# A change to a kernel

A Trainium2 kernel in Tile for eight cores. Each change is traced through the code before it is run; then its result is given, and at the end why.

## The inputs

From the reference program:

~~~python
kernel_name = 'mk_flamingo_gated_d1_seqx_r8_35eb1a'
~~~

The reference program's inputs, by name, type and shape, before any split over the cores:

~~~text
x: bfloat16 [32, 128, 128]
ctx_1024: bfloat16 [32, 128, 128]
g_xattn: bfloat16 [1]
g_ffn: bfloat16 [1]
L0_ffn_in_proj_w: bfloat16 [384, 128]
L0_ffn_in_proj_b: bfloat16 [384]
L0_ffn_out_proj_w: bfloat16 [128, 128]
L0_ffn_out_proj_b: bfloat16 [128]
L0_ffn_gate_w: bfloat16 [8, 128]
L0_ffn_gate_b: bfloat16 [8]
L0_ffn_expert_w: bfloat16 [8, 128, 128]
L0_ffn_expert_b: bfloat16 [8, 128]
L0_ffn_ln1_w: bfloat16 [128]
L0_ffn_ln1_b: bfloat16 [128]
L0_ffn_ln2_w: bfloat16 [128]
L0_ffn_ln2_b: bfloat16 [128]
~~~

## The kernel

This version passes the check below. Lines that stand in the diff are not repeated here, as marked.

~~~python
import numpy as np
import ml_dtypes
import concourse.bass as bass
from concourse import mybir
AF = mybir.ActivationFunctionType
ALU = mybir.AluOpType
BF = mybir.dt.bfloat16
F32 = mybir.dt.float32
SCALE = 8.0 ** -0.5
EPS = 1e-5
def input_shard_spec():
    ax = ("core_a", "core_b", "hbm")
    return {"x": (ax, None, None), "ctx_1024": (ax, None, None)}
def _tables():
    t = np.arange(128)
    ident = np.eye(128)
    hm = ((t[:, None] // 8) % 4 == np.arange(4)[None, :]).astype(np.float64)
    head_mask = np.repeat(hm, 128, axis=1)
    mask = np.where(t[:, None] <= t[None, :], 0.0, -1e30)
    inv = 1.0 / 10000.0 ** (np.arange(0, 8, 2) / 8.0)
    ang = t[:, None] * inv[None, :]
    cos = np.tile(np.repeat(np.cos(ang), 2, axis=1), (1, 16))
    sin = np.tile(np.repeat(np.sin(ang), 2, axis=1) * np.tile([1.0, -1.0], 4)[None, :], (1, 16))
    cen = ident - 1.0 / 128.0
    tie = np.zeros((128, 8))
    tie[1] = -np.arange(8) * 2.0 ** -18
    a = np.concatenate([ident, head_mask], axis=1)
    b = np.concatenate([mask, cos, sin, cen, tie], axis=1)
    return a.astype(ml_dtypes.bfloat16), b.astype(ml_dtypes.bfloat16)
def bc(ap, axis, n):
    a = ap.unsqueeze(axis)
# ... lines 32 to 219 stand in the diff
        ln1f = sb([128, 2], F32, name="ln1f")
        wgi = sb([128, 136], name="wgi")
# ... lines 222 to 354 stand in the diff
~~~

## The check

Each version is built for the chip and then run in the instruction-level simulator with its race detector on. The run must end, and the outputs must be finite and agree with the reference within bounds. A version can fail by a data race, a semaphore race, a deadlock, NaN or inf, wrong values, a read of memory that it has not written, or a refusal by the build. The simulator fills memory that was never written with NaN and refuses most reads of bytes that still belong to an earlier tile. Tile gives a tile its slot at its first write; tiles of one tag take their slots in the order in which the code first writes them, while other ready work may be reordered; a deadlock over slots is found when the kernel is built. The race detector takes semaphore waits and drains, with what follows from them, as order. Queue order serves between TensorE's matmuls and transposes, except in the row-tile case below; on another engine it does not order a compute instruction's write after an earlier compute instruction's read, whatever the distance. It also counts as data races, when nothing orders them, two engines on one PSUM bank and 32-partition quadrant, reads included; two matmuls from different row tiles of one tiling mode into one bank and quadrant; and two Pool instructions in which different Q7 cores both read or both write the same 16 partitions, the cores being counted from each operand's start partition. A wait on an engine's compute instruction covers its earlier compute instructions. Most reads of SBUF or PSUM bytes last written under another tensor's name are refused, padding included.

## Change 1, to the kernel above

~~~diff
--- before.py
+++ after.py
@@ -32,188 +32,272 @@
     s = list(a.shape)
     s[axis] = n
     return a.to_broadcast(s)
+class Plan:
+    OUT = {"PE": 200, "ACT": 110, "DVE": 110, "POOL": 130}
+    OWN = {"PE": 0, "ACT": 60, "DVE": 130, "POOL": 105}
+    def __init__(self, banks):
+        self.ops, self.wr, self.rd, self.banks = [], {}, {}, banks
+        self.holds = {}
+    def src(self, key, t):
+        self.ops.append(dict(alt=[], t=t, fn=None, deps=[], bias=0, al=[], keys=[]))
+        self.wr.setdefault(key, []).append(len(self.ops) - 1)
+    def op(self, alt, fn, rd=(), wr=(), al=(), bias=0):
+        deps = sorted({d for k in rd for d in self.wr[k]})
+        i = len(self.ops)
+        for tag, key in al:
+            self.holds[key] = tag
+        self.ops.append(dict(alt=alt, t=0, fn=fn, deps=deps, bias=bias, al=list(al), keys=list(rd) + list(wr)))
+        for k in wr:
+            self.wr.setdefault(k, []).append(i)
+        return i
+    def emit(self):
+        ops, n = self.ops, len(self.ops)
+        users = [[] for _ in ops]
+        for i, o in enumerate(ops):
+            for d in o["deps"]:
+                users[d].append(i)
+        tail = [0] * n
+        for i in range(n - 1, -1, -1):
+            o = ops[i]
+            c = min((a[1] for a in o["alt"]), default=0)
+            tail[i] = c + 110 + max((tail[u] for u in users[i]), default=0)
+        prio = [tail[i] + ops[i]["bias"] for i in range(n)]
+        last = {}
+        for i, o in enumerate(ops):
+            for k in o["keys"]:
+                if k in self.holds:
+                    last.setdefault(k, set()).add(i)
+        free = dict(self.banks)
+        eng_t = {"PE": 0, "ACT": 0, "DVE": 0, "POOL": 0}
+        end, who, left = [None] * n, [None] * n, set(range(n))
+        order, t, busy = [], 0, []
+        release = []
+        for i in list(left):
+            if not ops[i]["alt"]:
+                end[i], who[i] = ops[i]["t"], "DMA"
+                left.discard(i)
+        def ready_at(i, e):
+            r = 0
+            for d in ops[i]["deps"]:
+                if end[d] is None:
+                    return None
+                w = who[d]
+                r = max(r, end[d] + (0 if w == "DMA" else self.OWN[e] if w == e else self.OUT[w]))
+            return r
+        while left:
+            for rel in [x for x in release if x[0] <= t]:
+                free[rel[1]] += 1
+                release.remove(rel)
+            best = None
+            nxt = []
+            for i in left:
+                for e, c in ops[i]["alt"]:
+                    r = ready_at(i, e)
+                    if r is None:
+                        break
+                    if eng_t[e] > t or r > t:
+                        nxt.append(max(eng_t[e], r))
+                        continue
+                    if any(free[tag] <= 0 for tag, _ in ops[i]["al"]):
+                        continue
+                    key = (prio[i], -c)
+                    if best is None or key > best[0]:
+                        best = (key, i, e, c)
+            if best is None:
+                nxt += [x[0] for x in release]
+                t = min(x for x in nxt if x > t)
+                continue
+            _, i, e, c = best
+            end[i], who[i] = t + c, e
+            eng_t[e] = t + c
+            left.discard(i)
+            order.append((t, i, e))
+            for tag, _ in ops[i]["al"]:
+                free[tag] -= 1
+            for k in ops[i]["keys"]:
+                if k in last and i in last[k]:
+                    last[k].discard(i)
+                    if not last[k]:
+                        release.append((end[i] + self.OUT[e], self.holds[k]))
+        self.total = max(x for x in end)
+        self.log = [(t, e, i) for t, i, e in order]
+        for t, i, e in order:
+            ops[i]["fn"](e)
 def kernel(tc, ins, outs):
     nc = tc.nc
     pe, act, dve, pool = nc.tensor, nc.scalar, nc.vector, nc.gpsimd
+    ENG = {"PE": pe, "ACT": act, "DVE": dve, "POOL": pool}
     out = outs[0]
     ta, tb = _tables()
     ta = nc.inline_tensor(ta, name="tab_a")
     tb = nc.inline_tensor(tb, name="tab_b")
     with (
         tc.tile_pool(name="cst", bufs=1) as cst,
-        tc.tile_pool(name="wk", bufs=2) as wk,
         tc.tile_pool(name="ps_sc", bufs=2, space=bass.MemoryType.PSUM) as ps_sc,
         tc.tile_pool(name="ps_pv", bufs=1, space=bass.MemoryType.PSUM) as ps_pv,
         tc.tile_pool(name="ps_mm", bufs=3, space=bass.MemoryType.PSUM) as ps_mm,
+        tc.manual_schedule(),
     ):
         def sb(shape, dt=BF, name=None):
             return cst.tile(shape, dt, name=name)
         def mm(n, dt=F32, name=None):
-            t = ps_mm.tile([128, 256 if dt == F32 else 512], dt, name=name, tag="mm")
+            t = ps_mm.tile([128, 512 if dt == F32 else 1024], dt, name=name, tag="mm")
             return t[:, 0:n]
         def mm3(k, dt=F32, name=None):
             return mm(128 * k, dt, name).rearrange("p (k q) -> p k q", k=k)
         x_r = ins["x"][:, :, :].rearrange("b s d -> s b d")
         x_sb = sb([128, 4, 128], name="x_sb")
+        t1 = sb([128, 640], name="t1")
+        c_sb = sb([128, 4, 128], name="c_sb")
+        gg = sb([128, 2], name="gg")
+        win = sb([128, 3, 128], name="win")
+        t2 = sb([128, 520], name="t2")
         nc.sync.dma_start(out=x_sb[:, 0:1], in_=x_r[:, 0:1])
-        t1 = sb([128, 640], name="t1")
         nc.scalar.dma_start(out=t1[:], in_=ta[:, :])
-        c_sb = sb([128, 4, 128], name="c_sb")
         nc.sync.dma_start(out=c_sb[:], in_=ins["ctx_1024"][:, :, :].rearrange("b s d -> s b d"))
         nc.sync.dma_start(out=x_sb[:, 1:4], in_=x_r[:, 1:4])
-        gg = sb([128, 2], name="gg")
         nc.sync.dma_start(out=gg[:, 0:1], in_=ins["g_xattn"][:].partition_broadcast(128))
         nc.sync.dma_start(out=gg[:, 1:2], in_=ins["g_ffn"][:].partition_broadcast(128))
-        win = sb([128, 3, 128], name="win")
         nc.sync.dma_start(out=win[:], in_=ins["L0_ffn_in_proj_w"][:, :].rearrange("(k o) i -> o k i", k=3))
-        t2 = sb([128, 520], name="t2")
         nc.sync.dma_start(out=t2[:], in_=tb[:, :])
         ident = t1[:, 0:128]
         hmask = t1[:, 128:640].rearrange("p (j q) -> p j q", j=4)
         mask, cos, sin, cen = (t2[:, 128 * i:128 * i + 128] for i in range(4))
         tie = t2[:, 512:520]
         ones = sb([128, 128], name="ones")
+        mhalf = sb([128, 4], F32, name="mhalf")
+        warm = sb([128, 1], F32, name="warm")
+        dve.memset(mhalf[:], -0.5)
         dve.memset(ones[:], 1.0)
-        mhalf = sb([128, 4], F32, name="mhalf")
-        dve.memset(mhalf[:], -0.5)
-        warm = sb([128, 1], F32, name="warm")
         act.activation(warm[:], mhalf[:, 0:1], AF.Exp)
         va1 = sb([128, 4, 16, 9], name="va1")
         va2 = sb([128, 4, 16, 9], name="va2")
-        pool.memset(va1[:, :, :, 8], 1.0)
-        pool.memset(va2[:, :, :, 8], 1.0)
         bqp = sb([128, 128], name="bqp")
-        pool.memset(bqp[:], 0.0)
         bop = sb([128, 128], name="bop")
-        pool.memset(bop[:], 0.0)
         cbp = sb([128, 128], name="cbp")
-        pool.memset(cbp[:], 0.0)
         gbp = sb([128, 8], name="gbp")
-        pool.memset(gbp[:], 0.0)
         wg = sb([128, 128], name="wg")
-        pool.memset(wg[:], 0.0)
         zb1 = sb([128, 256], name="zb1")
-        pool.memset(zb1[:], 0.0)
+        gt = sb([128, 4, 128], name="gt")
+        for z in (bqp, gbp, wg, cbp):
+            pool.memset(z[:], 0.0)
+        dve.memset(va1[:, :, :, 8], 1.0)
+        wo = sb([128, 128], name="wo")
+        bvo = sb([128, 2], name="bvo")
+        ln1 = sb([128, 2], name="ln1")
+        wex = sb([128, 8, 128], name="wex")
+        bex = sb([8, 128], name="bex")
+        ln2 = sb([128, 2, 128], name="ln2")
         nc.sync.dma_start(out=bqp[0:1, :], in_=ins["L0_ffn_in_proj_b"][0:128].unsqueeze(0))
-        wo = sb([128, 128], name="wo")
         nc.sync.dma_start(out=wo[:], in_=ins["L0_ffn_out_proj_w"][:, :])
-        bvo = sb([128, 2], name="bvo")
         nc.sync.dma_start(out=bvo[:, 0:1], in_=ins["L0_ffn_in_proj_b"][256:384].unsqueeze(1))
         nc.sync.dma_start(out=bvo[:, 1:2], in_=ins["L0_ffn_out_proj_b"][:].unsqueeze(1))
-        ln1 = sb([128, 2], name="ln1")
         nc.sync.dma_start(out=ln1[:, 0:1], in_=ins["L0_ffn_ln1_w"][:].unsqueeze(1))
         nc.sync.dma_start(out=ln1[:, 1:2], in_=ins["L0_ffn_ln1_b"][:].unsqueeze(1))
         nc.sync.dma_start(out=wg[0:8, :], in_=ins["L0_ffn_gate_w"][:, :])
         nc.sync.dma_start(out=gbp[0:1, :], in_=ins["L0_ffn_gate_b"][:].unsqueeze(0))
-        wex = sb([128, 8, 128], name="wex")
         nc.sync.dma_start(out=wex[:], in_=ins["L0_ffn_expert_w"][:, :, :].rearrange("e f d -> f e d"))
-        bex = sb([8, 128], name="bex")
         nc.sync.dma_start(out=bex[:], in_=ins["L0_ffn_expert_b"][:, :])
         nc.sync.dma_start(out=cbp[8:9, :], in_=ins["L0_ffn_ln1_b"][:].unsqueeze(0))
-        ln2 = sb([128, 2, 128], name="ln2")
         nc.sync.dma_start(out=ln2[:, 0], in_=ins["L0_ffn_ln2_w"][:].partition_broadcast(128))
         nc.sync.dma_start(out=ln2[:, 1], in_=ins["L0_ffn_ln2_b"][:].partition_broadcast(128))
-        gt = [sb([128, 128], name=f"gt{i}") for i in range(2)]
-        for i in range(2):
-            pool.memset(gt[i][:], 0.0)
-            pool.memset(gt[i][:, 8:9], 1.0)
-        def rstd(var, n, tag):
-            ve = wk.tile([128, n], F32, name="ve", tag="ve" + tag)
-            pool.tensor_scalar(ve[:], var, EPS, 1.0, ALU.add, ALU.mult)
-            r = wk.tile([128, n], F32, name="rs", tag="rs" + tag)
-            pool.tensor_tensor(r[:], ve[:], mhalf[:, :n], ALU.pow)
-            return r
+        P = Plan({"sc": 2, "pv": 1, "mm": 3})
+        for k, t in dict(x0=2200, t1=3000, c=3800, x=4700, g=4500, win=5200, t2=6200, bqp=6500, wo=7000, bvo=8000, ln1=9000,
+                         wg=9300, gbp=9600, wex=10500, bex=11000, cb9=11300, ln2=12500).items():
+            P.src(k, t)
+        T = {}
+        def ev(e, dst, src):
+            (act.copy if e == "ACT" else ENG[e].tensor_copy)(dst, src)
+        def op(e, c, fn, rd=(), wr=(), al=(), b=None):
+            alt = [(e, c)] if isinstance(e, str) else list(zip(e, c))
+            P.op(alt, fn, rd, wr, al, 0 if b is None else BIAS[b])
+        BIAS = [6000, 4000, 2000, 0]
+        AD = ("ACT", "DVE")
+        for i, (z, v) in enumerate(((va2[:, :, :, 8], 1.0), (bop[:], 0.0), (zb1[:], 0.0))):
+            op("POOL", 300, lambda e, z=z, v=v: pool.memset(z, v), wr=[("va2", b) for b in range(4)] if i == 0 else ["bop0"] if i == 1 else ["zb1"])
+        def gt_init(e):
+            pool.memset(gt[:], 0.0)
+            pool.memset(gt[:, :, 8:9], 1.0)
+        op("POOL", 700, gt_init, wr=[("gt", b) for b in range(4)])
+        def rstd(key, var, n, b):
+            T[key] = sb([128, n], F32, name=f"r{len(T)}")
+            ve = sb([128, n], F32, name=f"ve{len(T)}")
+            def f(e):
+                pool.tensor_scalar(ve[:], var, EPS, 1.0, ALU.add, ALU.mult)
+                pool.tensor_tensor(T[key][:], ve[:], mhalf[:, :n], ALU.pow)
+            op("POOL", 760 if n == 1 else 1090, f, [("mv", key)], [key], b=b)
+        def stats(key, src, rd, cost, b):
+            s = sb([128, 6], F32, name=f"s{len(T)}")
+            m = sb([128, 2], F32, name=f"m{len(T)}")
+            T["m", key] = m
+            op("DVE", cost, lambda e: dve.bn_stats(s[:], src()), rd, [("st", key)], b=b)
+            op("DVE", 75, lambda e: dve.bn_aggr(m[:], s[:]), [("st", key)], [("mv", key)], b=b)
+        tg = sb([128, 2], F32, name="tg")
+        xn = sb([128, 4, 128], name="xn")
+        kT1 = sb([128, 4, 128], name="kT1")
+        qm1 = sb([128, 4, 4, 128], name="qm1")
+        op("ACT", 95, lambda e: act.activation(tg[:], gg[:], AF.Tanh), ["g"], ["tg"])
+        def kt_t(e):
+            T["kT1p"] = mm3(4, BF, "kT1p")
+            for b in range(4):
+                pe.transpose(T["kT1p"][:, b], c_sb[:, b], ident)
+        op("PE", 428, kt_t, ["t1", "c"], ["kT1p"], al=[("mm", "kT1p")], b=0)
+        op(AD, (520, 331), lambda e: ev(e, kT1[:], T["kT1p"]), ["kT1p"], ["kT1"], b=0)
         st = sb([128, 4, 6], F32, name="st")
         mv = sb([128, 4, 2], F32, name="mv")
-        xn = sb([128, 4, 128], name="xn")
-        kT1 = sb([128, 4, 128], name="kT1")
-        qm1 = [sb([128, 4, 128], name=f"qm1_{b}") for b in range(4)]
-        tg = sb([128, 2], F32, name="tg")
-        def q_prep(b, r):
-            dve.tensor_scalar(xn[:, b], x_sb[:, b], mv[:, b, 0:1], r, ALU.subtract, ALU.mult)
-            ps = mm(128, BF, "qp")
-            pe.transpose(ps, xn[:, b], ident)
-            dve.tensor_tensor(qm1[b][:], bc(ps, 1, 4), hmask, ALU.mult)
-        dve.bn_stats(st[:, 0], x_sb[:, 0])
-        dve.bn_aggr(mv[:, 0], st[:, 0])
-        r0 = rstd(mv[:, 0, 1:2], 1, "1")
-        ps = mm3(4, BF, "kT1p")
         for b in range(4):
-            pe.transpose(ps[:, b], c_sb[:, b], ident)
-        dve.tensor_copy(kT1[:], ps)
-        q_prep(0, r0[:])
-        act.activation(tg[:], gg[:], AF.Tanh)
+            op("DVE", 202, lambda e, b=b: dve.bn_stats(st[:, b], x_sb[:, b]), ["x0" if b == 0 else "x"], [("st1", b)], b=b)
+            op("DVE", 75, lambda e, b=b: dve.bn_aggr(mv[:, b], st[:, b]), [("st1", b)], [("mv", ("r1", min(b, 1)))], b=b)
+        rstd(("r1", 0), mv[:, 0, 1:2], 1, 0)
+        rstd(("r1", 1), mv[:, 1:4, 1], 3, 1)
         for b in range(4):
-            act.mul(va1[:, b, :, 0:8], c_sb[:, b].rearrange("p (h d) -> p h d", h=16), tg[:, 0:1])
-        for b in range(1, 4):
-            dve.bn_stats(st[:, b], x_sb[:, b])
-        for b in range(1, 4):
-            dve.bn_aggr(mv[:, b], st[:, b])
-        rs = rstd(mv[:, 1:4, 1], 3, "3")
+            def va(e, b=b):
+                src = c_sb[:, b].rearrange("p (h d) -> p h d", h=16)
+                if e == "ACT":
+                    act.mul(va1[:, b, :, 0:8], src, tg[:, 0:1])
+                else:
+                    pool.tensor_scalar(va1[:, b, :, 0:8], src, tg[:, 0:1], 1.0, ALU.mult, ALU.mult)
+            op(("POOL", "ACT"), (340, 293), va, ["c", "tg"], [("va1", b)], b=b)
+            def xnf(e, b=b):
+                r = T["r1", min(b, 1)]
+                dve.tensor_scalar(xn[:, b], x_sb[:, b], mv[:, b, 0:1], r[:, max(b - 1, 0):max(b, 1)], ALU.subtract, ALU.mult)
+            op("DVE", 223, xnf, [("r1", min(b, 1))], [("xn", b)], b=b)
+            def qpf(e, b=b):
+                T["qp", b] = mm(128, BF, f"qp{b}")
+                pe.transpose(T["qp", b], xn[:, b], ident)
+            op("PE", 107, qpf, [("xn", b), "t1"], [("qp", b)], al=[("mm", ("qp", b))], b=b)
+            op("DVE", 335, lambda e, b=b: dve.tensor_tensor(qm1[:, b], bc(T["qp", b], 1, 4), hmask, ALU.mult),
+               [("qp", b)], [("qm", 1, b)], b=b)
         r_all = sb([128, 8, 16], F32, name="r_all")
-        def attention(kT, qm, va, causal):
-            pv = ps_pv.tile([128, 256], F32, name="pv", tag="pv")[:, 0:144].rearrange("p (h d) -> p h d", d=9)
+        def attention(L, b, kT, qm, va, causal, keys):
             for hf in range(2):
-                sc = ps_sc.tile([128, 2, 512], F32, name="sc", tag="sc")
-                if causal:
+                S = ("S", L, b, hf)
+                def sf(e, hf=hf, S=S):
+                    sc = T[S] = ps_sc.tile([128, 2, 512], F32, name="sc", tag="sc")
+                    if causal:
+                        for g in range(2):
+                            pe.matmul(sc[:, g], lhsT=ident, rhs=bc(mask, 1, 4), start=True, stop=False)
                     for g in range(2):
-                        pe.matmul(sc[:, g], lhsT=ident, rhs=bc(mask, 1, 4), start=True, stop=False)
-                for g in range(2):
-                    lo = 32 * (2 * hf + g)
-                    pe.matmul(sc[:, g], lhsT=kT[lo:lo + 32], rhs=qm[lo:lo + 32], start=not causal, stop=True)
-                p = wk.tile([128, 8, 128], BF, name="p", tag="p", bufs=3)
-                act.activation(p[:], sc[:].rearrange("p g (j q) -> p (g j) q", j=4), AF.Exp, scale=SCALE)
-                for i in range(8):
-                    h = 8 * hf + i
-                    pe.matmul(pv[:, h], lhsT=p[:, i], rhs=va[:, h], start=True, stop=True)
-            return pv
-        def normalize(pv, idx, dt, tag):
-            r = r_all[:, idx]
-            dve.reciprocal(r, pv[:, :, 8])
-            o = wk.tile([128, 16, 8], dt, name="o", tag=tag)
-            dve.tensor_tensor(o[:], pv[:, :, 0:8], bc(r, 2, 8), ALU.mult)
-            return o
-        def stats(src):
-            s = wk.tile([128, 6], F32, name="s6", tag="s6", bufs=3)
-            m = wk.tile([128, 2], F32, name="m2", tag="m2", bufs=3)
-            dve.bn_stats(s[:], src)
-            dve.bn_aggr(m[:], s[:])
-            return m, rstd(m[:, 1:2], 1, "1")
-        x2s, hTs, kT2, qm2 = [], [], [], []
-        def layer1(b):
-            pv = attention(kT1[:, b], qm1[b][:].rearrange("p j q -> p (j q)"), va1[:, b], False)
-            o = normalize(pv, b, F32, "o1")
-            x2 = sb([128, 128], F32, name=f"x2_{b}")
-            dve.tensor_tensor(x2[:], o[:].rearrange("p h d -> p (h d)"), x_sb[:, b], ALU.add)
-            x2s.append(x2)
-        def prep2(b):
-            m, r = stats(x2s[b][:])
-            h = wk.tile([128, 128], BF, name="h", tag="h")
-            dve.tensor_scalar(h[:], x2s[b][:], m[:, 0:1], r[:], ALU.subtract, ALU.mult)
-            hc = wk.tile([128, 2, 128], BF, name="hc", tag="hc")
-            pool.tensor_tensor(hc[:, 1].rearrange("p (i t) -> p i t", t=2)[:, :, ::-1], h[:].rearrange("p (i t) -> p i t", t=2),
-                               sin.rearrange("p (i t) -> p i t", t=2), ALU.mult)
-            dve.tensor_tensor(hc[:, 0], h[:], cos, ALU.mult)
-            ps = mm3(2, F32, "hp")
-            pe.matmul(ps[:, 0], lhsT=h[:], rhs=ident, start=True, stop=True)
-            pe.matmul(ps[:, 1], lhsT=hc[:, 0], rhs=ident, start=True, stop=False)
-            pe.matmul(ps[:, 1], lhsT=hc[:, 1], rhs=ident, start=False, stop=True)
-            hT = sb([128, 2, 128], name=f"hT{b}")
-            act.copy(hT[:], ps)
-            ps = mm3(2, F32, "qkp")
-            pe.matmul(ps[:, 0], lhsT=wT[:, 0], rhs=hT[:, 1], start=True, stop=False)
-            pe.matmul(ps[:, 0], lhsT=bqp[:], rhs=ones[:], start=False, stop=True)
-            pe.matmul(ps[:, 1], lhsT=wT[:, 1], rhs=hT[:, 1], start=True, stop=True)
-            pv = mm(128, F32, "vp")
-            pe.matmul(pv, lhsT=hT[:, 0], rhs=wT[:, 2], start=True, stop=True)
-            qk = sb([128, 2, 128], name=f"qk{b}")
-            act.copy(qk[:], ps)
-            act.copy(va2[:, b, :, 0:8], pv.rearrange("p (h d) -> p h d", h=16))
-            qm = sb([128, 4, 128], name=f"qm2_{b}")
-            dve.tensor_tensor(qm[:], bc(qk[:, 0], 1, 4), hmask, ALU.mult)
-            hTs.append(hT)
-            kT2.append(qk)
-            qm2.append(qm)
+                        lo = 32 * (2 * hf + g)
+                        pe.matmul(sc[:, g], lhsT=kT[lo:lo + 32], rhs=qm[lo:lo + 32], start=not causal, stop=True)
+                op("PE", 1200 if causal else 640, sf, keys + ["t2"] * causal, [S], al=[("sc", S)], b=b)
+                p = sb([128, 8, 128], name=f"p{L}{b}{hf}")
+                op("ACT", 904, lambda e, p=p, S=S: act.activation(p[:], T[S][:].rearrange("p g (j q) -> p (g j) q", j=4), AF.Exp, scale=SCALE),
+                   [S], [("p", L, b, hf)], b=b)
+                def pvf(e, hf=hf, p=p):
+                    if hf == 0:
+                        T["pv", L, b] = ps_pv.tile([128, 16, 9], F32, name="pv", tag="pv")
+                    for i in range(8):
+                        h = 8 * hf + i
+                        pe.matmul(T["pv", L, b][:, h], lhsT=p[:, i], rhs=va[:, h], start=True, stop=True)
+                op("PE", 320, pvf, [("p", L, b, hf), (f"va{L}", b)] + [("pv", L, b)] * hf, [("pv", L, b)],
+                   al=[("pv", ("pv", L, b))] if hf == 0 else [], b=b)
+            r = r_all[:, 4 * L - 4 + b]
+            op("DVE", 165, lambda e: dve.reciprocal(r, T["pv", L, b][:, :, 8]), [("pv", L, b)], [("r", L, b)], b=b)
+            o = sb([128, 16, 8], F32 if L == 1 else BF, name=f"o{L}{b}")
+            op("DVE", 202, lambda e: dve.tensor_tensor(o[:], T["pv", L, b][:, :, 0:8], bc(r, 2, 8), ALU.mult),
+               [("pv", L, b), ("r", L, b)], [("o", L, b)], b=b)
+            return o[:].rearrange("p h d -> p (h d)")
         wT = sb([128, 3, 128], name="wT")
         woT = sb([128, 128], name="woT")
         weT = sb([128, 8, 128], name="weT")
@@ -222,133 +306,171 @@
         cg = sb([128, 8], F32, name="cg")
         w2t = sb([128, 128], F32, name="w2t")
         b2t = sb([128, 128], F32, name="b2t")
-        def weights_a():
-            ps = mm3(3, BF, "wTp")
+        def wt_t(e):
+            T["wTp"] = mm3(3, BF, "wTp")
             for k in range(3):
-                pe.transpose(ps[:, k], win[:, k], ident)
-            dve.tensor_copy(wT[:], ps)
-        def weights_b():
-            ps = mm(128, F32, "woTp")
-            pe.matmul(ps, lhsT=wo[:], rhs=cen, start=True, stop=True)
-            act.copy(woT[:], ps)
-            ps = mm(128, F32, "bop_p")
+                pe.transpose(T["wTp"][:, k], win[:, k], ident)
+        op("PE", 321, wt_t, ["t1", "win"], ["wTp"], al=[("mm", "wTp")])
+        op(AD, (400, 265), lambda e: ev(e, wT[:], T["wTp"]), ["wTp"], ["wT"])
+        def wo_t(e):
+            T["woTp"] = mm(128, F32, "woTp")
+            pe.matmul(T["woTp"], lhsT=wo[:], rhs=cen, start=True, stop=True)
+        op("PE", 107, wo_t, ["t2", "wo"], ["woTp"], al=[("mm", "woTp")])
+        op(AD, (158, 198), lambda e: ev(e, woT[:], T["woTp"]), ["woTp"], ["woT"])
+        def bo_f(e):
+            ps = T["bopp"] = mm(128, F32, "bop_p")
             pe.matmul(ps, lhsT=bvo[:, 0:1].to_broadcast([128, 128]), rhs=woT[:], start=True, stop=False)
             pe.matmul(ps, lhsT=bvo[:, 1:2].to_broadcast([128, 128]), rhs=cen, start=False, stop=True)
-            dve.tensor_copy(bop[0:1, :], ps[0:1])
-            pool.tensor_copy(ln1f[:], ln1[:])
-            pool.tensor_copy(zb1[:, 127:128], ln1[:, 1:2])
-            pool.tensor_copy(wgi[:, 8:136], ident)
-            ps = mm(128, BF, "gwp")
-            pe.transpose(ps, wg[:], ident)
-            dve.tensor_copy(wgi[:, 0:8], ps[:, 0:8])
-            ps = mm(8, F32, "cgp")
+        op("PE", 214, bo_f, ["t2", "bvo", "woT"], ["bopp"], al=[("mm", "bopp")])
+        op(AD, (158, 198), lambda e: ev(e, bop[0:1, :], T["bopp"][0:1]), ["bopp", "bop0"], ["bop"])
+        op("POOL", 125, lambda e: pool.tensor_copy(ln1f[:], ln1[:]), ["ln1"], ["ln1f"])
+        op("POOL", 125, lambda e: pool.tensor_copy(zb1[:, 127:128], ln1[:, 1:2]), ["ln1", "zb1"], ["zb"])
+        op(("POOL", "DVE"), (230, 102), lambda e: ENG[e].tensor_copy(wgi[:, 8:136], ident), ["t1"], ["wgi8"])
+        def gw_t(e):
+            T["gwp"] = mm(128, BF, "gwp")
+            pe.transpose(T["gwp"], wg[:], ident)
+        op("PE", 107, gw_t, ["t1", "wg"], ["gwp"], al=[("mm", "gwp")])
+        op("DVE", 70, lambda e: dve.tensor_copy(wgi[:, 0:8], T["gwp"][:, 0:8]), ["gwp"], ["wgi"])
+        def cg_f(e):
+            ps = T["cgp"] = mm(8, F32, "cgp")
             pe.matmul(ps, lhsT=ones[:], rhs=tie, start=True, stop=False)
             pe.matmul(ps, lhsT=ones[:], rhs=gbp[:], start=False, stop=False)
             pe.matmul(ps, lhsT=ln1[:, 1:2].to_broadcast([128, 128]), rhs=wgi[:, 0:8], start=False, stop=True)
-            dve.tensor_copy(cg[:], ps)
-            for q in range(2):
-                ps = mm3(4, BF, "weTp")
-                for e in range(4):
-                    pe.transpose(ps[:, e], wex[:, 4 * q + e], ident)
-                dve.tensor_copy(weT[:, 4 * q:4 * q + 4], ps)
-            ps = mm(128, F32, "cbp_p")
-            for e in range(8):
-                pe.matmul(ps, lhsT=zb1[:, 127 - e:255 - e], rhs=weT[:, e], start=(e == 0), stop=(e == 7))
-            dve.tensor_tensor(cbp[0:8, :], ps[0:8], bex[:], ALU.add)
-            pool.tensor_scalar(w2t[:], ln2[:, 0], tg[:, 1:2], 1.0, ALU.mult, ALU.mult)
-            pool.tensor_scalar(b2t[:], ln2[:, 1], tg[:, 1:2], 1.0, ALU.mult, ALU.mult)
-        def attn2(b):
-            pv = attention(kT2[b][:, 1], qm2[b][:].rearrange("p j q -> p (j q)"), va2[:, b], True)
-            return normalize(pv, 4 + b, BF, "o2")
-        def moe(b, o, yout):
-            x2b = wk.tile([128, 128], F32, name="x2b", tag="x2b")
-            pool.tensor_tensor(x2b[:], x2s[b][:], b2t[:], ALU.add)
-            ps = mm(128, BF, "oT")
-            pe.transpose(ps, o[:].rearrange("p h d -> p (h d)"), ident)
-            oT = wk.tile([128, 128], BF, name="oTs", tag="oTs")
-            dve.tensor_copy(oT[:], ps)
-            hT = hTs[b][:, 0]
-            yp = mm3(2, F32, "yp")
-            pe.matmul(yp[:, 0], lhsT=hT, rhs=ident, start=True, stop=False)
-            pe.matmul(yp[:, 0], lhsT=ones[:], rhs=bop[:], start=False, stop=False)
-            pe.matmul(yp[:, 1], lhsT=ident, rhs=hT, start=False, stop=False)
-            pe.matmul(yp[:, 1], lhsT=bop[:], rhs=ones[:], start=False, stop=False)
-            pe.matmul(yp[:, 0], lhsT=oT[:], rhs=woT[:], start=False, stop=False)
-            pe.matmul(yp[:, 1], lhsT=woT[:], rhs=oT[:], start=False, stop=True)
-            m, r = stats(yp[:, 0])
-            yw = wk.tile([128, 128], BF, name="yw", tag="yw")
-            act.mul(yw[:], yp[:, 1], ln1f[:, 0:1])
-            lz = mm(136, F32, "lz")
-            pe.matmul(lz, lhsT=yw[:], rhs=wgi[:], start=True, stop=True)
-            zp = ps_sc.tile([128, 8, 128], F32, name="zp", tag="sc")
-            for q in range(2):
-                pe.matmul(zp[:, 4 * q:4 * q + 4], lhsT=yw[:], rhs=weT[:, 4 * q:4 * q + 4], start=True, stop=True)
-            l = wk.tile([128, 8], F32, name="l", tag="l")
-            dve.scalar_tensor_tensor(l[:], lz[:, 0:8], r[:], cg[:], ALU.mult, ALU.add)
-            z9 = wk.tile([128, 128], BF, name="z9", tag="z9")
-            act.mul(z9[:], lz[:, 8:136], r[:])
-            m8 = wk.tile([128, 8], F32, name="m8", tag="m8")
-            dve.max(m8[:], l[:])
-            d = wk.tile([128, 8], F32, name="d", tag="d")
-            dve.tensor_tensor(d[:], l[:], m8[:, 0:1].to_broadcast([128, 8]), ALU.subtract)
-            e8 = wk.tile([128, 8], F32, name="e8", tag="e8")
-            z = wk.tile([128, 1], F32, name="z", tag="z")
-            act.activation(e8[:], d[:], AF.Exp, accum_out=z[:])
-            sl = wk.tile([128, 8], F32, name="sl", tag="sl")
-            dve.tensor_tensor(sl[:], l[:], m8[:, 1:2].to_broadcast([128, 8]), ALU.is_ge)
-            zs = wk.tile([128, 8, 128], BF, name="zs", tag="zs")
-            act.copy(zs[:], zp[:])
-            rz = wk.tile([128, 1], F32, name="rz", tag="rz")
-            dve.reciprocal(rz[:], z[:])
-            es = wk.tile([128, 8], F32, name="es", tag="es")
-            dve.tensor_tensor(es[:], e8[:], sl[:], ALU.mult)
-            rr = wk.tile([128, 1], F32, name="rr", tag="rr")
-            dve.tensor_tensor(rr[:], rz[:], r[:], ALU.mult)
-            g2 = wk.tile([128, 8, 2], BF, name="g2", tag="g2")
-            dve.tensor_tensor(g2[:], bc(es[:], 2, 2), bc(rr[:].to_broadcast([128, 8]), 2, 2), ALU.mult)
-            g = gt[b % 2]
-            dve.tensor_tensor(g[:, 0:8], es[:], rz[:].to_broadcast([128, 8]), ALU.mult)
-            dg = wk.tile([128, 8, 128], BF, name="dg", tag="dg")
-            dve.tensor_tensor(dg[:].rearrange("p e (i t) -> p e i t", t=2), bc(ident.rearrange("p (i t) -> p i t", t=2), 1, 8),
-                              bc(g2[:], 2, 64), ALU.mult)
-            gps = mm(128, BF, "gT")
-            pe.transpose(gps, g[:], ident)
-            gT = wk.tile([128, 128], BF, name="gTs", tag="gTs")
-            act.copy(gT[:], gps)
-            ps = mm(128, F32, "y2")
-            pe.matmul(ps, lhsT=ident, rhs=z9[:], start=True, stop=False)
-            pe.matmul(ps, lhsT=gT[:], rhs=cbp[:], start=False, stop=False)
-            for e in range(8):
-                pe.matmul(ps, lhsT=dg[:, e], rhs=zs[:, e], start=False, stop=(e == 7))
-            m, r = stats(ps)
-            t = wk.tile([128, 128], F32, name="t", tag="t")
-            dve.scalar_tensor_tensor(t[:], ps, m[:, 0:1], w2t[:], ALU.subtract, ALU.mult)
-            dve.scalar_tensor_tensor(yout, t[:], r[:], x2b[:], ALU.mult, ALU.add)
+        op("PE", 130, cg_f, ["t2", "gbp", "ln1", "wgi"], ["cgp"], al=[("mm", "cgp")])
+        op("DVE", 73, lambda e: dve.tensor_copy(cg[:], T["cgp"]), ["cgp"], ["cg"])
+        def we_t(e):
+            T["weTp"] = mm3(8, BF, "weTp")
+            for x in range(8):
+                pe.transpose(T["weTp"][:, x], wex[:, x], ident)
+        op("PE", 856, we_t, ["t1", "wex"], ["weTp"], al=[("mm", "weTp")])
+        op("DVE", 600, lambda e: ev(e, weT[:], T["weTp"]), ["weTp"], ["weT"])
+        def cb_f(e):
+            ps = T["cbpp"] = mm(128, F32, "cbpp")
+            for x in range(8):
+                pe.matmul(ps, lhsT=zb1[:, 127 - x:255 - x], rhs=weT[:, x], start=(x == 0), stop=(x == 7))
+        op("PE", 856, cb_f, ["weT", "zb"], ["cbpp"], al=[("mm", "cbpp")])
+        op("DVE", 202, lambda e: dve.tensor_tensor(cbp[0:8, :], T["cbpp"][0:8], bex[:], ALU.add), ["cbpp", "bex", "cb9"], ["cbp"])
+        op("POOL", 340, lambda e: pool.tensor_scalar(w2t[:], ln2[:, 0], tg[:, 1:2], 1.0, ALU.mult, ALU.mult), ["ln2", "tg"], ["w2t"])
+        op("POOL", 340, lambda e: pool.tensor_scalar(b2t[:], ln2[:, 1], tg[:, 1:2], 1.0, ALU.mult, ALU.mult), ["ln2", "tg"], ["b2t"])
         o_r = out[:, :, :].rearrange("(r b) s d -> s r b d", r=8)
-        def send(b, y):
-            every = sb([128, 8, 128], name=f"every{b}")
-            with tc.collective(replica_groups=[list(range(8))], shared_outs=[every[:]], sems=1) as cc:
-                (recv,) = cc.sems
-                cc.remote_dma_broadcast_einops(every[:], y[:], remote_sem=recv, repeat="R p f -> S p R f")
-                cc.wait_inc(recv, 16, acquire=[every[:]])
-            nc.sync.dma_start(out=o_r[:, :, b], in_=every[:])
-        q_prep(1, rs[:, 0:1])
-        layer1(0)
-        q_prep(2, rs[:, 1:2])
-        weights_a()
-        layer1(1)
-        q_prep(3, rs[:, 2:3])
-        prep2(0)
-        layer1(2)
-        prep2(1)
-        layer1(3)
-        weights_b()
-        prep2(2)
-        o0 = attn2(0)
-        prep2(3)
+        def batch(b):
+            o1 = attention(1, b, kT1[:, b], qm1[:, b].rearrange("p j q -> p (j q)"), va1[:, b], False, [("qm", 1, b), "kT1"])
+            x2 = sb([128, 128], F32, name=f"x2_{b}")
+            op(("DVE", "POOL"), (202, 409), lambda e: ENG[e].tensor_tensor(x2[:], o1, x_sb[:, b], ALU.add), [("o", 1, b)], [("x2", b)], b=b)
+            k = ("rs2", b)
+            stats(k, lambda: x2[:], [("x2", b)], 202, b)
+            rstd(k, T["m", k][:, 1:2], 1, b)
+            h = sb([128, 128], name=f"h{b}")
+            hc = sb([128, 2, 128], name=f"hc{b}")
+            op("DVE", 256, lambda e: dve.tensor_scalar(h[:], x2[:], T["m", k][:, 0:1], T[k][:], ALU.subtract, ALU.mult), [k, ("x2", b)], [("h", b)], b=b)
+            prs = "p (i t) -> p i t"
+            op(("DVE", "POOL"), (135, 383), lambda e: ENG[e].tensor_tensor(hc[:, 0], h[:], cos, ALU.mult), [("h", b), "t2"], [("hc", b)], b=b)
+            op(("DVE", "POOL"), (135, 383), lambda e: ENG[e].tensor_tensor(hc[:, 1].rearrange(prs, t=2)[:, :, ::-1], h[:].rearrange(prs, t=2),
+               sin.rearrange(prs, t=2), ALU.mult), [("h", b), "t2"], [("hc", b)], b=b)
+            def hp(e):
+                ps = T["hp", b] = mm3(2, F32, f"hp{b}")
+                pe.matmul(ps[:, 0], lhsT=h[:], rhs=ident, start=True, stop=True)
+                pe.matmul(ps[:, 1], lhsT=hc[:, 0], rhs=ident, start=True, stop=False)
+                pe.matmul(ps[:, 1], lhsT=hc[:, 1], rhs=ident, start=False, stop=True)
+            op("PE", 320, hp, [("h", b), ("hc", b)], [("hp", b)], al=[("mm", ("hp", b))], b=b)
+            hT = sb([128, 2, 128], name=f"hT{b}")
+            op(AD, (264, 331), lambda e: ev(e, hT[:], T["hp", b]), [("hp", b)], [("hT", b)], b=b)
+            def qkp(e):
+                ps = T["qkv", b] = mm3(3, F32, f"qkv{b}")
+                pe.matmul(ps[:, 0], lhsT=wT[:, 0], rhs=hT[:, 1], start=True, stop=False)
+                pe.matmul(ps[:, 0], lhsT=bqp[:], rhs=ones[:], start=False, stop=True)
+                pe.matmul(ps[:, 1], lhsT=wT[:, 1], rhs=hT[:, 1], start=True, stop=True)
+                pe.matmul(ps[:, 2], lhsT=hT[:, 0], rhs=wT[:, 2], start=True, stop=True)
+            op("PE", 428, qkp, [("hT", b), "wT", "bqp"], [("qkv", b)], al=[("mm", ("qkv", b))], b=b)
+            qk = sb([128, 2, 128], name=f"qk{b}")
+            op(AD, (264, 331), lambda e: ev(e, qk[:], T["qkv", b][:, 0:2]), [("qkv", b)], [("qk", b)], b=b)
+            op(AD, (158, 198), lambda e: ev(e, va2[:, b, :, 0:8], T["qkv", b][:, 2].rearrange("p (h d) -> p h d", h=16)), [("qkv", b)], [("va2", b)], b=b)
+            qm = sb([128, 4, 128], name=f"qm2_{b}")
+            op("DVE", 335, lambda e: dve.tensor_tensor(qm[:], bc(qk[:, 0], 1, 4), hmask, ALU.mult), [("qk", b)], [("qm", 2, b)], b=b)
+            o2 = attention(2, b, qk[:, 1], qm[:].rearrange("p j q -> p (j q)"), va2[:, b], True, [("qm", 2, b)])
+            def otp(e):
+                T["oTp", b] = mm(128, BF, f"oTp{b}")
+                pe.transpose(T["oTp", b], o2, ident)
+            op("PE", 107, otp, [("o", 2, b)], [("oTp", b)], al=[("mm", ("oTp", b))], b=b)
+            oT = sb([128, 128], name=f"oT{b}")
+            op(AD, (158, 131), lambda e: ev(e, oT[:], T["oTp", b]), [("oTp", b)], [("oT", b)], b=b)
+            def ypf(e):
+                yp = T["yp", b] = mm3(2, F32, f"yp{b}")
+                ht = hT[:, 0]
+                pe.matmul(yp[:, 0], lhsT=ht, rhs=ident, start=True, stop=False)
+                pe.matmul(yp[:, 0], lhsT=ones[:], rhs=bop[:], start=False, stop=False)
+                pe.matmul(yp[:, 0], lhsT=oT[:], rhs=woT[:], start=False, stop=True)
+                pe.matmul(yp[:, 1], lhsT=ident, rhs=ht, start=True, stop=False)
+                pe.matmul(yp[:, 1], lhsT=bop[:], rhs=ones[:], start=False, stop=False)
+                pe.matmul(yp[:, 1], lhsT=woT[:], rhs=oT[:], start=False, stop=True)
+            op("PE", 642, ypf, [("oT", b), "woT", "bop"], [("yp", b)], al=[("mm", ("yp", b))], b=b)
+            k1 = ("rs3", b)
+            stats(k1, lambda: T["yp", b][:, 0], [("yp", b)], 198, b)
+            rstd(k1, T["m", k1][:, 1:2], 1, b)
+            r = T[k1]
+            yw = sb([128, 128], name=f"yw{b}")
+            op("ACT", 251, lambda e: act.mul(yw[:], T["yp", b][:, 1], ln1f[:, 0:1]), [("yp", b), "ln1f"], [("yw", b)], b=b)
+            def lzf(e):
+                T["lz", b] = mm(136, F32, f"lz{b}")
+                pe.matmul(T["lz", b], lhsT=yw[:], rhs=wgi[:], start=True, stop=True)
+            op("PE", 113, lzf, [("yw", b), "wgi", "wgi8"], [("lz", b)], al=[("mm", ("lz", b))], b=b)
+            def zpf(e):
+                zp = T["zp", b] = ps_sc.tile([128, 8, 128], F32, name="zp", tag="sc")
+                for q in range(2):
+                    pe.matmul(zp[:, 4 * q:4 * q + 4], lhsT=yw[:], rhs=weT[:, 4 * q:4 * q + 4], start=True, stop=True)
+            op("PE", 854, zpf, [("yw", b), "weT"], [("zp", b)], al=[("sc", ("zp", b))], b=b)
+            zs = sb([128, 8, 128], name=f"zs{b}")
+            op(AD, (904, 1135), lambda e: ev(e, zs[:], T["zp", b][:]), [("zp", b)], [("zs", b)], b=b)
+            f8 = {n: sb([128, 8], F32, name=f"{n}{b}") for n in ("l", "m8", "d", "e8", "sl", "es")}
+            l, m8, d, e8, sl, es = (f8[n] for n in ("l", "m8", "d", "e8", "sl", "es"))
+            z, rz, rr = (sb([128, 1], F32, name=f"{n}{b}") for n in ("z", "rz", "rr"))
+            g2 = sb([128, 8, 2], name=f"g2{b}")
+            dg = sb([128, 8, 128], name=f"dg{b}")
+            z9 = sb([128, 128], name=f"z9{b}")
+            op("DVE", 138, lambda e: dve.scalar_tensor_tensor(l[:], T["lz", b][:, 0:8], r[:], cg[:], ALU.mult, ALU.add), [("lz", b), k1, "cg"], [("l", b)], b=b)
+            op("ACT", 251, lambda e: act.mul(z9[:], T["lz", b][:, 8:136], r[:]), [("lz", b), k1], [("z9", b)], b=b)
+            op("DVE", 77, lambda e: dve.max(m8[:], l[:]), [("l", b)], [("m8", b)], b=b)
+            op("DVE", 75, lambda e: dve.tensor_tensor(d[:], l[:], m8[:, 0:1].to_broadcast([128, 8]), ALU.subtract), [("m8", b)], [("d", b)], b=b)
+            op("ACT", 193, lambda e: act.activation(e8[:], d[:], AF.Exp, accum_out=z[:]), [("d", b)], [("e8", b)], b=b)
+            op("DVE", 75, lambda e: dve.tensor_tensor(sl[:], l[:], m8[:, 1:2].to_broadcast([128, 8]), ALU.is_ge), [("m8", b)], [("sl", b)], b=b)
+            op("DVE", 75, lambda e: dve.reciprocal(rz[:], z[:]), [("e8", b)], [("rz", b)], b=b)
+            op("DVE", 75, lambda e: dve.tensor_tensor(es[:], e8[:], sl[:], ALU.mult), [("e8", b), ("sl", b)], [("es", b)], b=b)
+            op("DVE", 75, lambda e: dve.tensor_tensor(rr[:], rz[:], r[:], ALU.mult), [("rz", b)], [("rr", b)], b=b)
+            op("DVE", 80, lambda e: dve.tensor_tensor(g2[:], bc(es[:], 2, 2), bc(rr[:].to_broadcast([128, 8]), 2, 2), ALU.mult),
+               [("es", b), ("rr", b)], [("g2", b)], b=b)
+            op("DVE", 75, lambda e: dve.tensor_tensor(gt[:, b, 0:8], es[:], rz[:].to_broadcast([128, 8]), ALU.mult), [("es", b), ("rz", b)], [("gt", b)], b=b)
+            op("DVE", 602, lambda e: dve.tensor_tensor(dg[:].rearrange("p e (i t) -> p e i t", t=2), bc(ident.rearrange(prs, t=2), 1, 8),
+               bc(g2[:], 2, 64), ALU.mult), [("g2", b)], [("dg", b)], b=b)
+            def gtp(e):
+                T["gTp", b] = mm(128, BF, f"gTp{b}")
+                pe.transpose(T["gTp", b], gt[:, b], ident)
+            op("PE", 107, gtp, [("gt", b)], [("gTp", b)], al=[("mm", ("gTp", b))], b=b)
+            gT = sb([128, 128], name=f"gT{b}")
+            op(AD, (158, 131), lambda e: ev(e, gT[:], T["gTp", b]), [("gTp", b)], [("gT", b)], b=b)
+            def y2f(e):
+                ps = T["y2", b] = mm(128, F32, f"y2{b}")
+                pe.matmul(ps, lhsT=ident, rhs=z9[:], start=True, stop=False)
+                pe.matmul(ps, lhsT=gT[:], rhs=cbp[:], start=False, stop=False)
+                for x in range(8):
+                    pe.matmul(ps, lhsT=dg[:, x], rhs=zs[:, x], start=False, stop=(x == 7))
+            op("PE", 800, y2f, [("z9", b), ("gT", b), "cbp", ("dg", b), ("zs", b)], [("y2", b)], al=[("mm", ("y2", b))], b=b)
+            k2 = ("rs4", b)
+            stats(k2, lambda: T["y2", b], [("y2", b)], 198, b)
+            rstd(k2, T["m", k2][:, 1:2], 1, b)
+            x2b = sb([128, 128], F32, name=f"x2b{b}")
+            op("POOL", 409, lambda e: pool.tensor_tensor(x2b[:], x2[:], b2t[:], ALU.add), [("x2", b), "b2t"], [("x2b", b)], b=b)
+            t = sb([128, 128], F32, name=f"t{b}")
+            op("DVE", 263, lambda e: dve.scalar_tensor_tensor(t[:], T["y2", b], T["m", k2][:, 0:1], w2t[:], ALU.subtract, ALU.mult),
+               [("mv", k2), ("y2", b), "w2t"], [("t", b)], b=b)
+            op("DVE", 263, lambda e: dve.scalar_tensor_tensor(ys[b][:], t[:], T[k2][:], x2b[:], ALU.mult, ALU.add), [("t", b), k2, ("x2b", b)], [("y", b)], b=b)
+            def send(e):
+                n = cc.remote_dma_broadcast_einops(every[b][:], ys[b][:], remote_sem=cc.sems[b], repeat="R p f -> S p R f")
+                cc.wait_inc(cc.sems[b], n, acquire=[every[b][:]])
+                nc.sync.dma_start(out=o_r[:, :, b], in_=every[b][:])
+            op("POOL", 300, send, [("y", b)], [("sent", b)], b=b)
+        ys = [sb([128, 128], name=f"y{b}") for b in range(4)]
+        every = [sb([128, 8, 128], name=f"every{b}") for b in range(4)]
         for b in range(4):
-            y = sb([128, 128], name=f"y{b}")
-            nxt = attn2(b + 1) if b < 3 else None
-            moe(b, o0, y[:])
-            send(b, y)
-            o0 = nxt
+            batch(b)
+        with tc.collective(replica_groups=[list(range(8))], shared_outs=[v[:] for v in every], sems=4) as cc:
+            P.emit()
~~~

### Trace

1. The diff, in its order.
 - `Plan`: a host-side list scheduler that holds `free` counts per PSUM tag and calls each closure in planned order.
 - Pools: `wk` goes and `tc.manual_schedule()` comes in; `mm` tiles become `[128, 512]` F32 or `[128, 1024]` BF.
 - Load block: same DMAs; `gt` becomes one `[128, 4, 128]` tile; the `va2`, `bop`, `zb1` memsets become planned ops.
 - `rstd`, `stats`, layer 1 and `attention`: per-use `sb` tiles replace rotating `wk` tiles; `pv` becomes `[128, 16, 9]`.
 - Weights: the same products as planned ops; `weTp` is one 8-block tile.
 - `batch(b)`: prep, attention 2, MoE and send, all temporaries from `sb` with names formed from `b`.
 - Tail: one `tc.collective` with `sems=4` around `P.emit()`.

2. PSUM space. `sc` is `[128, 2, 512]` F32, 4096 bytes, 2 banks, times 2 bufs: 4 banks. `pv` is 16*9*4 = 576 bytes, padded to 1 bank. `mm` is 512*4 = 2048 bytes, or 1024*2 = 2048 bytes, 1 bank times 3. The total is 4 + 1 + 3 = 8, which the Trainium skill's PSUM page gives as the number of banks. The largest views are `mm3(8, BF)` at 2048 bytes and `mm3(3)` at 1536 bytes. Fits.

3. Does the plan ever open a PSUM tile while an older one has readers still unemitted? `last[k]` collects every op whose `rd` or `wr` names the held key, and `release` is appended only when that set is empty. `("qkv", b)` is named by the `qk` copy and the `va2` copy; `("yp", b)` by `bn_stats` and `yw`; `("lz", b)` by `l` and `z9`; `("y2", b)` by `bn_stats` and `t`; `("pv", L, b)` by both halves, the reciprocal and `o`. All readers are counted, so the PSUM tags cannot block in emitted order.

4. Accumulation groups. In `ypf` the three matmuls of `yp[:, 0]` end with `stop=True` before `yp[:, 1]` begins with `start=True`. The second start clears the bank's written bits but not its data, and nothing adds to `yp[:, 0]` afterwards. `qkv` goes the same way: slot 0 finishes its two matmuls, then slots 1 and 2 are single. In `sf`, `sc[:, 0]` and `sc[:, 1]` are separate banks, so the two row tiles of one half do not meet. Clean.

5. Could a planned op read before its writer is emitted? The `gt` write `gt[:, b, 0:8]` lists only `("es", b)` and `("rz", b)`, not `gt_init`. If `gt_init` came later it would zero the gates. The four opening Pool ops have no deps and are ready at t = 0: 300 + 300 + 300 + 700 = 1600, while the first source, `x0`, is at 2200. `gt_init` is emitted first. The `va2` column-8 memset is covered likewise. `hmask` follows `t1` through `qp`; `cbp` has its zeros, row 8 through `cb9`, and rows 0:8. `r[:, max(b - 1, 0):max(b, 1)]` gives 0:1, 0:1, 1:2, 2:3, inside widths 1 and 3.

6. Names. `sb` is `return cst.tile(shape, dt, name=name)` in a pool with `bufs=1`, with no tag and no assigned variable at that call. Do the tiles get separate slots only through their name? They must: were the tag common to all `sb` calls, `x_sb`, `t1` and `c_sb` would share one slot in the passing version too. So equal names mean one tag and one slot, and generated names need checking against each other and the fixed ones.
 - `r{len(T)}`, `ve{len(T)}`: r0/ve1, r1/ve2, then r3/ve4 and so on. `T` grows only in `rstd` and `stats` while ops are declared, so they are distinct.
 - `s2`, `m2`, `s4`, `m4`, up to the twenties; `m8{b}` gives m80 to m83. Distinct.
 - `p{L}{b}{hf}`, `o{L}{b}`, `h{b}`, `hc{b}`, `z{b}`, `z9{b}`, `g2{b}`, `x2_{b}`, `x2b{b}`: distinct.
 - `t = sb([128, 128], F32, name=f"t{b}")`: t0, t1, t2, t3. The fixed tiles are `t1 = sb([128, 640], name="t1")` and `t2 = sb([128, 520], name="t2")`. Two collisions, at b = 1 and b = 2.

7. What does the collision at b = 1 do? Tag `t1` has one slot, sized to the larger tile: 640*2 = 1280 bytes against 128*4 = 512. The first tile written is the table, by `nc.scalar.dma_start(out=t1[:], in_=ta[:, :])`. The second is batch 1's `t`, first written by `dve.scalar_tensor_tensor(t[:], T["y2", b], ...)`. That write needs the slot, and the slot is free only once every accessor of the table is done.

8. Are there table accessors emitted after that write? `ident = t1[:, 0:128]` and `hmask` are views of it. In `batch(3)`: `hp` uses `rhs=ident`, `qm` uses `hmask`, `otp`, `ypf`, `dg`, `gtp` and `y2f` all use `ident`. The biases are `[6000, 4000, 2000, 0]`, so at each contested stage batch 1 beats batches 2 and 3 by 2000 and 4000, and all batches run the same chain through the same engines. Batch 1's `t` therefore comes well before batch 3's `y2f`, the latest `ident` read. The DVE op `dg` of batch 3 also stands behind `t` of batch 1 in the DVE's order.

9. Following it: `t` of batch 1 waits for release of the table; the release waits for batch 3's `dg` and `y2f`; `dg` stands after `t` in the DVE's order that `manual_schedule` fixes, and `y2f` reads `dg`. `dg` on the DVE cannot pass `t`. The circle closes without any timing. Could the old tile simply be overwritten instead? The rule given is that a slot passes on at first write after release, and that a deadlock over slots is found at build, so the cycle is met before any stale read.

10. The b = 2 collision, briefly: table `t2` holds `mask`, `cos`, `sin`, `cen`; its last readers are batch 3's rotary ops and causal scores, and all of them could precede batch 2's `t`. That one may close, but it does not help b = 1.

11. The remaining place, the send: `cc.sems[b]` is separate per batch, `n` comes from the broadcast call, and `acquire` covers `every[b]` before the output DMA. No shared count arises between batches.

12. Weighing. PSUM slots, accumulation and plan dependencies hold. The shared name `t1` in a one-slot pool makes batch 1's final stage wait on a table that batch 3 still has to read. This depends on emitted order only and would be met at build time. The forecast is a deadlock over slots; the small doubt is how the builder treats a repeated name.

Verdict before the run: it deadlocks (chance of passing: 6 in 100).

### Result

The version deadlocked.

~~~text
concourse.bass_interp.DeadlockException: Deadlock detected!
Tile t1_271 (needed by I-917, InstTensorScalarPtr from kernel.py::463) is waiting for a slot of tag 't1' (without tag= or offset=, a tile's tag is its name) of pool 'cst' (bufs=1); all of that tag's slots are held by t1_109.
If the tiles on a line above must be live at the same time, raise bufs= for their tag or give some of them another tag.
Core 0, ins I-921, InstReciprocal from kernel.py::436 deadlocked waiting for instruction I-917, InstTensorScalarPtr from kernel.py::463 to start in instruction I-921
Core 0, ins I-922, InstTensorTensor from kernel.py::437 deadlocked waiting for instruction I-921, InstReciprocal from kernel.py::436 to start in instruction I-922
Core 0, ins I-923, InstTensorTensor from kernel.py::438 deadlocked waiting for instruction I-921, InstReciprocal from kernel.py::436 to complete in instruction I-923
Core 0, ins I-923, InstTensorTensor from kernel.py::438 deadlocked waiting for instruction I-922, InstTensorTensor from kernel.py::437 to start in instruction I-923
Core 0, ins I-924, InstTensorTensor from kernel.py::441 deadlocked waiting for instruction I-921, InstReciprocal from kernel.py::436 to complete in instruction I-924
Core 0, ins I-924, InstTensorTensor from kernel.py::441 deadlocked waiting for instruction I-922, InstTensorTensor from kernel.py::437 to complete in instruction I-924
Core 0, ins I-924, InstTensorTensor from kernel.py::441 deadlocked waiting for instruction I-923, InstTensorTensor from kernel.py::438 to start in instruction I-924
Core 0, ins I-925, InstTensorTensor from kernel.py::439 deadlocked waiting for instruction I-922, InstTensorTensor from kernel.py::437 to complete in instruction I-925
Core 0, ins I-925, InstTensorTensor from kernel.py::439 deadlocked waiting for instruction I-923, InstTensorTensor from kernel.py::438 to complete in instruction I-925
Core 0, ins I-925, InstTensorTensor from kernel.py::439
~~~

## Trying a fix

Steps 6 to 9 found it: `t1_271`, batch 1's `t` written by I-917, waits for the one slot held by table `t1_109`. The printed message is cut. The repair needs names outside `t1` and `t2`, which also mends the slip at b = 2; no other generated name collides.

~~~diff
--- before.py
+++ after.py
@@ -460,5 +460,5 @@
             x2b = sb([128, 128], F32, name=f"x2b{b}")
             op("POOL", 409, lambda e: pool.tensor_tensor(x2b[:], x2[:], b2t[:], ALU.add), [("x2", b), "b2t"], [("x2b", b)], b=b)
-            t = sb([128, 128], F32, name=f"t{b}")
+            t = sb([128, 128], F32, name=f"tmul{b}")
             op("DVE", 263, lambda e: dve.scalar_tensor_tensor(t[:], T["y2", b], T["m", k2][:, 0:1], w2t[:], ALU.subtract, ALU.mult),
                [("mv", k2), ("y2", b), "w2t"], [("t", b)], b=b)
~~~

With `tmul0` to `tmul3`, no batch tile asks for a table's slot, and both cycles lose their first wait. The two tiles that shared a slot now add 2 * 512 = 1024 bytes per partition, small beside the SBUF space. The remaining risk is what the build stop hid: races around the single collective and its four semaphores, or values. The PSUM counts and the plan's dependencies hold on recount, so a pass is likely. Chance of passing: 80 in 100.

The patched version passed the check.

The run confirms that renaming `t` alone cures the fault; it was not run on a chip. It adds no order, keeps the whole change and gives up 1024 bytes per partition. Renaming the tables instead would have served as well. The forecast's "both cycles" claims too much: the message shows only the wait over tag `t1`, and whether the b = 2 name closed a cycle was never shown.

## Why change 1 failed

The rule is the one in the message: "without tag= or offset=, a tile's tag is its name". In `cst`, with `bufs=1`, an equal name is therefore an equal slot. Before the change `t` came from `wk` under its own tag "t", in another pool, so the tables never had to give up their slots while `ident` and `hmask` were still being read.

On a chip. The build stops while the instructions are being ordered, so no program exists and nothing reaches a chip.

The trace in hindsight. Steps 6 to 9 decided it: the equal names, the single slot, the table readers emitted later. The result confirms the b = 1 collision and that an equal name means an equal tag, which step 6 had inferred from the passing code.

Step 8's order of batches rested on the biases without running the planner, and which reader closes the cycle is not printed. The b = 2 collision stays untested alone; the patched version lacks it. Step 1 is wrong on one point: in `batch(b)` the tiles made by `rstd` and `stats` take their names from `len(T)`, not from `b`, as step 6 has it.

To carry over. When rotating, tagged tiles become untagged tiles of a one-slot pool with generated names, expand every generated name and compare it with the fixed names, since there an equal name is an equal slot.
